# A change to a kernel

A Trainium2 kernel in raw Bass. Each change is traced through the code before it is run; then its result is given, and at the end why.

## The inputs

From the reference program:

~~~python
kernel_name = 'mk_adaln_d2_jaxref_r4_989a66'
~~~

The reference program's inputs, by name, type and shape:

~~~text
L0_attn_x: float32 [8, 1024, 256]
L0_attn_W_qkv: float32 [256, 768]
L0_attn_W_out: float32 [256, 256]
L0_ffn_w_gate: float32 [704, 256]
L0_ffn_w_up: float32 [704, 256]
L0_ffn_w_down: float32 [256, 704]
L0_c: float32 [8, 256]
L0_wmod: float32 [256, 1536]
L1_attn_W_in: float32 [1024, 256]
L1_attn_conv_w: float32 [512, 1, 4]
L1_attn_conv_b: float32 [512]
L1_attn_W_x: float32 [96, 512]
L1_attn_W_dt: float32 [512, 64]
L1_attn_b_dt: float32 [512]
L1_attn_log_A: float32 [512, 16]
L1_attn_D_param: float32 [512]
L1_attn_W_out: float32 [256, 512]
L1_attn_ln_w: float32 [256]
L1_attn_ln_b: float32 [256]
L1_ffn_base_W: float32 [256, 256]
L1_ffn_base_b: float32 [256]
L1_ffn_shared_A: float32 [16, 256]
L1_ffn_shared_B: float32 [256, 16]
L1_ffn_routed_A: float32 [6, 16, 256]
L1_ffn_routed_B: float32 [6, 256, 16]
L1_ffn_router_W: float32 [6, 256]
L1_ffn_router_b: float32 [6]
L1_c: float32 [8, 256]
L1_wmod: float32 [256, 1536]
~~~

## The kernel

This version passes the check below. Parts that the changes do not touch are left out, as marked.

~~~python
import math
from contextlib import ExitStack
import numpy as np
import concourse.bass as bass
from concourse import mybir
F32 = mybir.dt.float32
BF16 = mybir.dt.bfloat16
I32 = mybir.dt.int32
ALU = mybir.AluOpType
ACT = mybir.ActivationFunctionType
AX = mybir.AxisListType
P = 128
T, D = 1024, 256
KD = D // P
QT = T // P
NH, HD = 16, 16
CH = 512
CT = CH // P
HG = 4
NG = NH // HG
# ... lines 21 to 25 left out
NEDGE = T // EDGE
# ... lines 27 to 38 left out
    def times(self, n, c=0):
        if isinstance(self.base, int):
            return n * (self.base * self.unroll + self.k) + c
        assert n * self.k + c >= 0
        return self.base * (n * self.unroll) + (n * self.k + c)
# ... lines 44 to 50 left out
def wait(eng, sem, value):
    if not isinstance(value, int) or value > 0:
        eng.wait_ge(sem, value)
# ... lines 54 to 61 left out
def pipeline(eng, step, total, unroll, first, lag):
    for s in range(total + lag):
        step(At(s // unroll, unroll, s % unroll), s < total, s)
def setup(nc, A, S, K):
    sems = []
    with ExitStack() as local:
        def sb(name, shape, dt=F32):
            return local.enter_context(nc.sbuf_tensor(name, shape, dt))
        def sem(name):
            sems.append(nc.alloc_semaphore(name=name))
            return sems[-1]
        B = A["L0_c"].shape[0]
        psT = [local.enter_context(nc.psum_tensor(f"psT{i}", [P, 512], F32)) for i in range(4)]
        psM = local.enter_context(nc.psum_tensor("psM", [B, 3, 512], F32))
        ct = sb("ct", [P, 2, KD, B])
        sct = sb("sct", [P, 2, KD, B])
        wmod = sb("wmod", [P, 2, KD, 6 * D])
        mod = sb("mod_sb", [B, 2, 6, D])
        sgn = sb("sgn", [B, 2, 2, D])
# ... lines 81 to 84 left out
        al, alr, edge = sb("al", [P, P]), sb("alr", [P, 2, P]), sb("edge", [P, 2, T], BF16)
# ... lines 86 to 102 left out
        def _(pool):
# ... lines 104 to 116 left out
            pool.affine_select(out=q_edge, in_=q_edge, compare_op=ALU.is_ge, fill=0.0,
                               base=own - EDGE, pattern=[[1, T]], channel_multiplier=-EDGE).then_inc(edge_set, 1)
            pool.affine_select(out=k_edge, in_=k_edge, compare_op=ALU.is_ge, fill=0.0,
                               base=own, pattern=[[1, T]], channel_multiplier=-EDGE).then_inc(edge_set, 1)
            pool.wait_ge(edge_set, 4)
            pool.affine_select(out=k_edge, in_=k_edge, compare_op=ALU.is_ge, fill=0.0,
                               base=EDGE - 1 - own, pattern=[[-1, T]], channel_multiplier=EDGE).then_inc(edge_set, 1)
# ... lines 124 to 133 left out
        def _(pe):
# ... lines 135 to 146 left out
            for (l, v) in ((0, SA), (0, CA), (1, SB), (1, CB)):
                for k in range(KD):
                    if j >= 4:
                        pe.wait_ge(ev_done, j - 3)
                    pe.transpose(psT[j % 4][:, 0:B], mod[:, l, v, k * P:(k + 1) * P], K["ident"][0:B, 0:B]).then_inc(tr_done, 1)
                    j += 1
        @block.vector
        def _(dve):
# ... lines 155 to 168 left out
            for l in range(2):
# ... lines 170 to 180 left out
                dve.scalar_tensor_tensor(out=gates, in0=sgn[:, l, :, :], scalar=-1.0, in1=gates, op0=ALU.add, op1=ALU.mult).then_inc(mod_done, 1)
                dve.tensor_scalar(scales, scales, 1.0, None, ALU.add).then_inc(mod_done, 1)
            j = 0
            for name in ("sa0", "ca0", "sb1", "cb1"):
                for k in range(KD):
                    dve.wait_ge(tr_done, j + 1)
                    dve.tensor_copy(K[name][:, k, :], psT[j % 4][:, 0:B]).then_inc(ev_done, 1)
                    j += 1
    release(nc, sems)
def load_unit(sp, S, K, g, b):
    for j in range(NPROD):
        for dst, parts, off in ((K["QS"], Q_PARTS, 0), (K["KS"], K_PARTS, D)):
            src = S["parts"][parts[j], off + g * HG * HD:off + (g + 1) * HG * HD, bass.ds(b * T, T)]
            sp.dma_start(dst[j * HD:(j + 1) * HD, g, :, :], src.rearrange("(h c) t -> c h t", c=HD)).then_inc(S["unit_in"][g], 16)
    sp.dma_start(K["V"][:, g, :, :], S["v"][bass.ds(b * T, T), g * HG * VW:(g + 1) * HG * VW].rearrange("(t p) c -> p t c", p=P)).then_inc(S["unit_in"][g], 16)
def project_qkv(nc, A, S, K):
    sems = []
    with ExitStack() as local:
        def sb(name, shape, dt=F32):
            return local.enter_context(nc.sbuf_tensor(name, shape, dt))
        def ps(name, shape, dt=F32):
            return local.enter_context(nc.psum_tensor(name, shape, dt))
        def sem(name):
            sems.append(nc.alloc_semaphore(name="a_" + name))
            return sems[-1]
        B = A["L0_attn_x"].shape[0]
        total = B * T // CH
        U = 2
# ... lines 209 to 216 left out
        xn = sb("a_xn", [P, 2, CT, D])
        hT = sb("a_hT", [P, 2, KD, CH])
# ... lines 219 to 224 left out
        w_in, x_in = sem("w_in"), [sem("x_in0"), sem("x_in1")]
        st_done, mv_done, rs_step, rs_done = sem("st_done"), sem("mv_done"), sem("rs_step"), sem("rs_done")
# ... lines 227 to 230 left out
        stored, half_set, ones_set = [sem("stored0"), sem("stored1")], sem("half"), sem("ones")
        block = local.enter_context(nc.Block())
        def roles(at, front, s):
            return (at if front else None, *((at.back(lag) if s >= lag and (not isinstance(at.base, int) or s - lag < total) else None) for lag in (1, 2)))
        def chunks(eng, step):
            pipeline(eng, lambda at, front, s: step(*roles(at, front, s)), total, U, U + 1, 2)
        @block.sync
        def _(sp):
            sp.dma_start(wqkv[:, :, :], A["L0_attn_W_qkv"].rearrange("(k p) n -> p k n", p=P)).then_inc(w_in, 16)
            def load(at):
                sl = at.k % 2
                wait(sp, xn_done, at.times(1, -1))
                sp.dma_start(x[:, sl, :, :], xin[bass.ds(at.times(CH), CH), :].rearrange("(t p) d -> p t d", p=P)).then_inc(x_in[sl], 16)
            def step(f, g, c):
                if f is not None and g is None:
                    load(f)
                if f is not None and (not isinstance(f.base, int) or f.base * U + f.k + 1 < total):
                    load(At(f.base, U, f.k + 1))
# ... lines 249 to 252 left out
                if f is None and g is None:
                    for sl in range(2):
                        sp.wait_ge(stored[sl], 64)
                    load_unit(sp, S, K, 0, 0)
                if c is not None:
                    sl = c.k % 2
                    tokens = bass.ds(c.times(CH), CH)
                    wait_before(sp, lo_done, c.times(4, 4), passed)
                    for p in range(NPART):
                        sp.dma_start(S["parts"][p].rearrange("(m q) t -> q m t", q=P)[:, :, tokens],
                                     part[:, sl, p, :, :]).then_inc(stored[sl], 16)
                    wait(sp, v_done, c.times(1, 1))
                    sp.dma_start(S["v"][tokens, :].rearrange("(t p) d -> p t d", p=P),
                                 v[:, sl, :, :, :].rearrange("p t h c -> p t (h c)")).then_inc(stored[sl], 16)
            chunks(sp, step)
            for sl in range(2):
                sp.wait_ge(stored[sl], 64 * total // 2)
        @block.vector
        def _(dve):
# ... lines 272 to 276 left out
            def step(f, g, c):
                if g is not None:
# ... lines 279 to 282 left out
                    for k in range(KD):
                        last = dve.tensor_scalar(hT[:, sl, k, :], tp[:, k, :], K["ca0"][:, k, bass.ds(b, 1)],
                                                 K["sa0"][:, k, bass.ds(b, 1)], ALU.mult, ALU.add)
                    last.then_inc(hT_done, 1)
                if f is not None:
                    sl = f.k % 2
                    wait(dve, x_in[sl], f.over(2, 16, 16))
# ... lines 290 to 313 left out
        def _(pool):
            pool.wait_ge(half_set, 3)
            def step(f, g, c):
# ... lines 317 to 321 left out
                pool.tensor_tensor(rstd[:, sl, :], mv[:, sl, :, 1], eps[:, :], ALU.add).then_inc(rs_step, 1)
                pool.tensor_tensor(nmr[:, sl, :], mv[:, sl, :, 0], minus[:, :], ALU.mult).then_inc(rs_step, 1)
                wait(pool, rs_step, f.times(3, 2))
                pool.tensor_tensor(rstd[:, sl, :], rstd[:, sl, :], half[:, :], ALU.pow).then_inc(rs_step, 1)
                wait(pool, rs_step, f.times(3, 3))
# ... lines 327 to 329 left out
        def _(act):
# ... lines 331 to 337 left out
            def step(f, g, c):
                if c is not None:
                    sl = c.k % 2
                    wait(act, stored[sl], c.over(2, 64))
# ... lines 342 to 346 left out
                if f is not None:
# ... lines 348 to 350 left out
                    for t in range(CT):
                        last = act.activation(xn[:, sl, t, :], x[:, sl, t, :], ACT.Identity,
# ... lines 353 to 362 left out
        def _(pe):
            pe.wait_ge(w_in, 16)
            def step(f, g, c):
                if g is not None:
# ... lines 367 to 369 left out
                    for t in range(CT):
                        for k in range(KD):
                            last = pe.transpose(tp[:, k, t * P:(t + 1) * P], xn[:, sl, t, k * P:(k + 1) * P], K["ident"][:, :])
                    last.then_inc(tr_done, 1)
                if c is not None:
                    sl = c.k % 2
                    wait(pe, hT_done, c.times(1, 1))
                    for m in range(4):
                        wait(pe, rest_done, c.times(4, m - 3))
                        for k in range(KD):
                            last = pe.matmul(qk[:, m, :], wqkv[:, k, m * P:(m + 1) * P], hT[:, sl, k, :],
# ... lines 381 to 383 left out
                    for t in range(CT):
                        for k in range(KD):
                            last = pe.matmul(vp[:, t, :], hT[:, sl, k, t * P:(t + 1) * P], wqkv[:, k, 2 * D:3 * D],
# ... lines 387 to 399 left out
def attend(nc, A, S, K):
    sems = []
    with ExitStack() as local:
        def sb(name, shape, dt=F32):
            return local.enter_context(nc.sbuf_tensor(name, shape, dt))
        def ps(name, shape, dt=F32):
            return local.enter_context(nc.psum_tensor(name, shape, dt))
        def sem(name):
            sems.append(nc.alloc_semaphore(name="b_" + name))
            return sems[-1]
        B = A["L0_attn_x"].shape[0]
        NQ = HG * QT
        total = B * NG
# ... lines 413 to 416 left out
        Pr = sb("b_P", [P, 2, HG, T])
# ... lines 418 to 429 left out
        OT = sb("b_OT", [P, T])
# ... lines 431 to 434 left out
        pO = ps("b_pO", [P, T])
# ... lines 436 to 444 left out
        def units(eng, step):
            def at(n):
                return At(n // NG, NG, n % NG) if n < total else None
            step(at(0), None)
            step(at(1), None)
            for u in range(total):
# ... lines 451 to 453 left out
        def joined_before(m, u):
# ... lines 455 to 457 left out
            return At(n // NG, NG, n % NG) if n < total else None
        def turned_before(u):
            return None if u is None or is_first(u) else u.back(1)
        LAST = At(B - 1, NG, NG - 1)
# ... lines 462 to 470 left out
        def _(sp):
            for half in range(2):
                sp.sem_inc(o_st[half], 16)
            def load(m):
                wait(sp, pv_done, m.times(QT, -QT * (NG - 1)))
                load_unit(sp, S, K, m.k % NG, m.over(NG))
# ... lines 477 to 481 left out
            def store(u):
                if u.k % 2:
                    half, b = u.k % NG // 2, u.over(NG)
                    wait(sp, o_done, u.times(1, 1))
                    sp.dma_start(S["o"][bass.ds(b * T, T), half * P:(half + 1) * P].rearrange("(t p) c -> p t c", p=P),
                                 O[:, :, half * P:(half + 1) * P]).then_inc(o_st[half], 16)
            def step(m, u):
                if m is not None and (not isinstance(m.base, int) or m.base * NG + m.k + 1 < total):
                    load(At(m.base, NG, m.k + 1))
# ... lines 491 to 498 left out
            for half in range(2):
                sp.wait_ge(o_st[half], 16 * B + 16)
# ... lines 501 to 530 left out
        def _(pe):
            pe.wait_ge(alp_put, 16 * NPART * NG)
            def scores(u, j):
# ... lines 534 to 539 left out
                if place == G_AT + RING:
                    after = 2 if not isinstance(u.base, int) or u.base * NG + u.k + 1 < total else 1
# ... lines 542 to 631 left out
        def _(dve):
# ... lines 633 to 646 left out
            def step(m, u):
                turned = turned_before(u)
                for j, (qt, c, heads, w) in enumerate(MAXES):
                    if m is not None:
                        wait(dve, s_mm, m.times(NM, j + 1))
                        maxima = Gc[:, m.k % 2, c, :].rearrange("p (h t) -> p h t", t=QT)
                        if c == 0 and len(heads) == 1:
                            last = dve.tensor_tensor_reduce(out=pS[:, j % RING, 0:w], in0=pS[:, j % RING, 0:w], in1=K["mask_qk"][:, 0:w],
                                                            scale=-1.0, scalar=-MASKED, op0=ALU.add, op1=ALU.min, accum_out=maxima[:, heads[0], qt:qt + 1])
# ... lines 656 to 682 left out
def prepare(nc, A, S, K):
    sems = []
    with ExitStack() as local:
        def sb(name, shape, dt=F32):
            return local.enter_context(nc.sbuf_tensor("w_" + name, shape, dt))
        def sem(name):
            sems.append(nc.alloc_semaphore(name="w_" + name))
            return sems[-1]
# ... lines 691 to 698 left out
        ffn_in, turn_in, pads, q_step, q_done, tr, ev, bias_in = (sem(n) for n in ("ffn_in", "turn_in", "pads", "q_step", "q_done", "tr", "ev", "bias_in"))
# ... lines 700 to 755 left out
        def _(pe):
            pe.wait_ge(turn_in, 16 * (14 + KD * NQB))
            for j, (src, dst) in enumerate(turns):
# ... lines 759 to 763 left out
                pe.transpose(psT[j % 8][0:cols, 0:rows], src, K["ident"][0:rows, 0:rows]).then_inc(tr, 1)
        @block.scalar
        def _(act):
            for j, (src, dst) in enumerate(turns):
                rows, cols = src.shape
                act.wait_ge(tr, j + 1)
# ... lines 770 to 779 left out
        def _(dve):
# ... lines 781 to 788 left out
            for w, n in ((gate, KF * D), (up, KF * D), (down, KD * FF)):
# ... lines 790 to 798 left out
                chained(dve.tensor_tensor(v[:, 0:n], v[:, 0:n], e[:, 0:n], ALU.add))
# ... lines 800 to 804 left out
def feed_forward(nc, A, S, K):
    sems = []
    with ExitStack() as local:
        def sb(name, shape, dt=F32):
            return local.enter_context(nc.sbuf_tensor("c_" + name, shape, dt))
        def ps(name, shape):
            return local.enter_context(nc.psum_tensor("c_" + name, shape, F32))
        def sem(name):
            sems.append(nc.alloc_semaphore(name="c_" + name))
            return sems[-1]
        B = A["L0_attn_x"].shape[0]
        total, U, FIRST = B * QT, 2 * QT, 12
        LAGS = LAG_E, LAG_N, LAG_D, LAG_B, LAG_H, LAG_Q, LAG_C, LAG_O, LAG_S, LAG_V = 1, 2, 3, 5, 6, 7, 8, 9, 10, 11
        XS, OS = 16, 4
# ... lines 819 to 821 left out
        o, oT, x = sb("o", [P, OS, D]), sb("oT", [P, 2, KD, P]), sb("x", [P, XS, D])
        gated, xn, h = sb("gated", [P, 2, D]), sb("xn", [P, 2, D]), sb("h", [P, 2, D])
# ... lines 824 to 832 left out
        p_tr, p_wo, p_gu, p_hT, p_dn = ps("tr", [P, 2, KD, P]), ps("wop", [P, D]), ps("gu", [P, 3 * 512]), ps("hT", [P, 2, 512]), ps("dn", [P, D])
        w_in, m_in, gb_in, t_in = sem("w_in"), [sem("m_in0"), sem("m_in1")], [sem("gb_in0"), sem("gb_in1")], [sem(f"t_in{i}") for i in range(4)]
        o_tr, oT_done, wo_mm, gated_d, x1_done = sem("o_tr"), sem("oT"), sem("wo_mm"), sem("gated"), sem("x1")
        st_done, mv_done, rs_step, rs_done, xn_done, h_step, h_done, half_s = (sem(n) for n in ("st", "mv", "rs_step", "rs", "xn", "h_step", "h", "half"))
# ... lines 837 to 839 left out
        h_tr, hqT_d, dn_mm, og_d, x2_d = sem("h_tr"), sem("hqT"), sem("dn_mm"), sem("outg"), sem("x2")
        sum_d, neg_d, var_d = sem("x2_sum"), sem("x2_neg"), sem("x2_var")
        stored, passed = [sem(f"stored{i}") for i in range(XS)], sem("passed")
# ... lines 843 to 845 left out
        def run(eng, step):
            def wrapped(at, front, s):
                n = at.base * U + at.k if isinstance(at.base, int) else None
                step(at if front else None, *(at.back(lag) if s >= lag and (n is None or n - lag < total) else None for lag in LAGS))
            pipeline(eng, wrapped, total, U, FIRST, LAG_V)
        @block.sync
        def _(sp):
            sp.dma_start(w_o[:, :, :], A["L0_attn_W_out"].rearrange("(k p) n -> p k n", p=P)).then_inc(w_in, 16)
            def load(n):
                if n.k % QT == 0:
                    wait(sp, h_done, n.times(1, -QT))
                    sp.dma_start(mrow[:, n.k // QT % 2, :, :].rearrange("p v d -> p (v d)"),
                                 S["mod"][bass.ds(n.over(QT), 1), 0, GA:GB, :].rearrange("b v d -> b (v d)").to_broadcast([P, 3 * D])).then_inc(m_in[n.k // QT % 2], 16)
                wait(sp, o_tr, n.times(1, 1 - OS))
                sp.dma_start(o[:, n.k % OS, :], S["o"][bass.ds(n.times(P), P), :]).then_inc(t_in[n.k % 4], 16)
                wait(sp, stored[n.k % XS], n.over(XS, 16))
                wait(sp, var_d, n.times(1, 1 - XS))
                sp.dma_start(x[:, n.k % XS, :], xin[bass.ds(n.times(P), P), :]).then_inc(t_in[n.k % 4], 16)
            def step(a, e, n_, d, b, h_, q, c, o_, s_, v_):
                if a is not None:
                    n = None if not isinstance(a.base, int) else a.base * U + a.k
                    if n == 0:
                        load(a)
                        load(At(a.base, U, a.k + 1))
                    if n is None or n + 2 < total:
                        load(At(a.base, U, a.k + 2))
# ... lines 872 to 875 left out
                if o_ is not None:
                    wait(sp, x2_d, o_.times(1, 1))
                    sp.dma_start(S["x2"][bass.ds(o_.times(P), P), :], x[:, o_.k % XS, :]).then_inc(stored[o_.k % XS], 16)
            run(sp, step)
            for i in range(XS):
                sp.wait_ge(stored[i], 16 * total // XS)
# ... lines 882 to 929 left out
        def _(act):
            act.wait_ge(half_s, 4)
            def step(a, e, n_, d, b, h_, q, c, o_, s_, v_):
# ... lines 933 to 945 left out
                if n_ is not None:
                    wait(act, rs_done, n_.times(1, 1))
                    wait(act, h_step, n_.times(1, -1))
                    act.activation(xn[:, n_.k % 2, :], x[:, n_.k % XS, :], ACT.Identity, bias=nmr[:, n_.k % 2, :], scale=rstd[:, n_.k % 2, :]).then_inc(xn_done, 1)
# ... lines 950 to 962 left out
                if v_ is not None:
                    n = v_.base * U + v_.k
                    wait(act, neg_d, v_.times(1, 1))
                    act.activation(unread[:, n % 2, :], x[:, n % XS, :], ACT.Square, bias=K["x2_neg"][:, n:n + 1], scale=1.0 / 16.0, accum_out=K["x2_var"][:, n:n + 1]).then_inc(var_d, 1)
                if s_ is not None:
# ... lines 968 to 970 left out
                    act.activation(unread[:, n % 2, :], x[:, n % XS, :], ACT.Copy, accum_out=x2_sum[:, n % 2, :]).then_inc(sum_d, 1)
            run(act, step)
        @block.gpsimd
        def _(pool):
# ... lines 975 to 977 left out
            def step(a, e, n_, d, b, h_, q, c, o_, s_, v_):
# ... lines 979 to 982 left out
                if n_ is not None:
# ... lines 984 to 986 left out
                    pool.tensor_tensor(h[:, sl, :], xn[:, sl, :], row(n_, CB), ALU.mult).then_inc(h_step, 1)
                    wait(pool, h_step, n_.times(1, 1))
                    pool.tensor_tensor(h[:, sl, :], h[:, sl, :], row(n_, SB), ALU.add).then_inc(h_done, 1)
                if d is not None:
                    sl = d.k % 2
                    wait(pool, xm_d, d.times(1, 1))
                    pool.tensor_tensor(xv[:, sl, :], xv[:, sl, :], xe[:, sl, :], ALU.add).then_inc(xt_d, 1)
# ... lines 994 to 998 left out
                if o_ is not None:
                    wait(pool, og_d, o_.times(1, 1))
                    pool.tensor_tensor(x[:, o_.k % XS, :], x[:, o_.k % XS, :], out_g[:, o_.k % 2, :], ALU.add).then_inc(x2_d, 1)
                if e is not None:
# ... lines 1003 to 1005 left out
                    pool.tensor_tensor(rstd[:, sl, :], mv[:, sl, 1:2], eps[:, :], ALU.add).then_inc(rs_step, 1)
                    pool.tensor_tensor(nmr[:, sl, :], mv[:, sl, 0:1], minus[:, :], ALU.mult).then_inc(rs_step, 1)
                    wait(pool, rs_step, e.times(3, 2))
                    pool.tensor_tensor(rstd[:, sl, :], rstd[:, sl, :], half[:, :], ALU.pow).then_inc(rs_step, 1)
                    wait(pool, rs_step, e.times(3, 3))
                    pool.tensor_tensor(nmr[:, sl, :], nmr[:, sl, :], rstd[:, sl, :], ALU.mult).then_inc(rs_done, 1)
                if a is not None:
                    wait(pool, gated_d, a.times(1, 1))
                    pool.tensor_tensor(x[:, a.k % XS, :], x[:, a.k % XS, :], gated[:, a.k % 2, :], ALU.add).then_inc(x1_done, 1)
            run(pool, step)
        @block.vector
        def _(dve):
            def step(a, e, n_, d, b, h_, q, c, o_, s_, v_):
# ... lines 1019 to 1068 left out
                if e is not None:
                    wait(dve, x1_done, e.times(1, 1))
                    dve.bn_stats(st[:, se, :], x[:, e.k % XS, :]).then_inc(st_done, 1)
# ... lines 1072 to 1080 left out
                if h_ is not None:
                    wait(dve, hm_d, h_.times(1, 1))
                    dve.scalar_tensor_tensor(out=hv[:, sh, :], in0=he[:, sh, :], scalar=ROUND, in1=hv[:, sh, :], op0=ALU.add, op1=ALU.add).then_inc(ht_d, 1)
# ... lines 1084 to 1087 left out
DN, NS, DR, TAPS = 512, 16, 64, 4
# ... lines 1089 to 1104 left out
def state_space(nc, A, S, K):
    sems = []
    with ExitStack() as local:
        def sb(name, shape, dt=F32):
            return local.enter_context(nc.sbuf_tensor("d_" + name, shape, dt))
        def ps(name, shape):
            return local.enter_context(nc.psum_tensor("d_" + name, shape, F32))
        def sem(name):
            sems.append(nc.alloc_semaphore(name="d_" + name))
            return sems[-1]
        B = A["L0_attn_x"].shape[0]
        total, U = B * T // CH, 2 * T // CH
# ... lines 1117 to 1119 left out
        x, h1, xnT, h1e = sb("x", [P, CT, D]), sb("h1", [P, CT, D]), sb("xnT", [P, KD, CH]), sb("h1e", [P, CT, D])
        st, mv, rstd, nmr, half = sb("st", [P, CT, 6]), sb("mv", [P, CT, 2]), sb("rstd", [P, CT]), sb("nmr", [P, CT]), sb("half", [P, B * QT])
        rstd_x, nmr_x = sb("rstd_x", [P, B * QT]), sb("nmr_x", [P, B * QT])
        eps, minus, sixteen, growth, v_max = sb("eps", [P, B * QT]), sb("minus", [P, CT]), sb("sixteen", [P, B * QT]), sb("growth", [P, 1]), sb("v_max", [P, 1])
# ... lines 1124 to 1136 left out
        y, dA, pC, pf = ps("y", [P, NQB, CH]), ps("dA", [P, 2, CH]), ps("C", [P, CH]), ps("f", [P, CH])
        w_in, const, set_up, x_in, e_in, m_in = sem("w_in"), sem("const"), sem("set_up"), sem("x_in"), sem("e_in"), [sem("m_in0"), sem("m_in1")]
        g_in = [sem("g_in0"), sem("g_in1")]
        stat, rs_step, rs, xn1, h_mul, h1_d, xn2, h1_st, passed = (
            sem(n) for n in ("stat", "rs_step", "rs", "xn1", "h_mul", "h1", "xn2", "h1_st", "passed"))
        front_mm, act_read, carried, silu_u, silu_z = (sem(n) for n in ("front_mm", "act_read", "carried", "silu_u", "silu_z"))
        hi_d, rest_d, mid_d, lo_d, mid_put = (sem(n) for n in ("hi", "rest", "mid", "lo", "mid_put"))
        exp_d, dt_d, dtu_d = (sem(n) for n in ("exp", "dt", "dtu"))
        b_st, b_in, cn_in = sem("b_st"), [sem("b_in0"), sem("b_in1")], [sem(f"cn_in{j}") for j in range(CR)]
        dtuT_mm, dtuT_put, bt_mm, bt_put, staged, turned_b = (sem(n) for n in ("dtuT_mm", "dtuT_put", "bt_mm", "bt_put", "staged", "turned_b"))
# ... lines 1147 to 1153 stand in the diff
        def roles(at, is_front, s):
            f = at if s < total and is_front else None
            return f, *((at.back(lag) if s >= lag and (not isinstance(at.base, int) or s - lag < total) else None) for lag in (1, 2, 3))
        def product(c, n):
            return dBu[:, c.times(NS, n) % BS, :, :]
        def before(at, n):
            return at.times(NS * MD, MD * (n - BS) + MD)
        def run(eng, *turns):
            def step(at, is_front, s):
                f, q, c, e = roles(at, is_front, s)
# ... lines 1164 to 1171 left out
            pipeline(eng, step, total, U, U, 3)
        @block.sync
        def _(sp):
# ... lines 1175 to 1182 left out
            def tokens(at):
                return bass.ds(at.times(CH), CH)
            def tiles(t):
                return t.rearrange("(t p) d -> p t d", p=P)
            def spread_b(at, g):
                rows = S["bs"][g * BG:(g + 1) * BG, tokens(at)]
                sp.dma_start(Bn[:, g % 2, :, :], rows.rearrange("(o n) t -> o n t", o=1).to_broadcast([P, BG, CH])).then_inc(b_in[g % 2], 16)
            def spread_c(at, j):
# ... lines 1191 to 1193 left out
                sp.dma_start(Cn[:, slot, :], S["bs"][row:row + 1, tokens(at)].to_broadcast([P, CH])).then_inc(cn_in[slot], 16)
            def load(f):
                if f.k % 2 == 0:
                    wait_before(sp, h1_d, f.times(1, -2), passed)
                    sp.dma_start(mrow[:, f.k // 2 % 2, SA:CA + 1, :].rearrange("p v d -> p (v d)"),
                                 S["mod"][bass.ds(f.over(2), 1), 1, SA:CA + 1, :].rearrange("b v d -> b (v d)").to_broadcast([P, 2 * D])).then_inc(m_in[f.k // 2 % 2], 16)
                wait_before(sp, front_mm, f.times(NF, TR + KD - NF), passed)
                sp.dma_start(x[:, :, :], tiles(S["x2"][tokens(f), :])).then_inc(x_in, 16)
# ... lines 1202 to 1204 left out
            def step(at, is_front, s):
                f, q, c, e = roles(at, is_front, s)
                for n in range(NS):
                    if n == 0 and f is not None:
                        load(f)
# ... lines 1210 to 1215 left out
                    if n == 8 and f is not None:
                        wait(sp, h1_d, f.times(1, 1))
                        sp.dma_start(tiles(S["r"][tokens(f), :]), h1[:, :, :]).then_inc(h1_st, 16)
                    if n == 10 and q is not None:
                        wait(sp, act_read, q.times(NF, WX + 1))
                        sp.dma_start(S["bs"][:, tokens(q)], xb[DR:DR + 2 * NS, :]).then_inc(b_st, 16)
                if q is not None:
                    wait(sp, b_st, q.times(16, 16))
                    for j in range(CR - 1):
                        spread_c(q, j)
                    for g in range(2):
                        if c is not None:
                            wait(sp, dBu_d, c.times(2 * NPB, MADE[NS - BG + BG * g]))
                        spread_b(q, g)
# ... lines 1230 to 1239 stand in the diff
                    wait(sp, ag_d, f.times(2, -4))
                    sp.dma_start(mrow[:, f.k // 2 % 2, GA, :], S["mod"][bass.ds(f.over(2), 1), 1, GA, :].to_broadcast([P, D])).then_inc(g_in[f.k // 2 % 2], 16)
            pipeline(sp, step, total, U, U, 3)
            sp.wait_ge(stored, 16 * total)
        @block.tensor
        def _(pe):
            pe.wait_ge(set_up, 1)
            def spread_c(c, n):
                if n in POOL_C:
                    return
# ... lines 1250 to 1280 left out
            def turn_step(c):
                wait(pe, dtu_d, c.times(1, 1))
                wait_before(pe, yz_d, c.times(1, 0), passed)
# ... lines 1284 to 1315 left out
            def output(e, j):
                if isinstance(e.base, int) and e.base * U + e.k + 2 >= total:
                    pe.wait_ge(act_read, NF * total)
                else:
                    wait(pe, act_read, e.times(NF, 2 * NF + (GT if j else CV + MD)))
                wait(pe, ag_d, e.times(2, j))
                wait(pe, yz_d, e.times(1, 1))
                wait(pe, e_in, e.times(16, 16))
                for t in (2 * j, 2 * j + 1):
                    p = pf[:, t % 2 * D:t % 2 * D + D]
                    pe.matmul(p, K["ident"][:, :], h1e[:, t, :], start=True, stop=False)
                    for i in range(NQB):
                        last = pe.matmul(p, dtu[:, e.k % 2, i, t * P:(t + 1) * P], K["w_outT"][:, i, :], start=False, stop=(i == NQB - 1))
                last.then_inc(out_mm, 1)
            def bank(q, i):
                wait(pe, act_read, q.times(NF, i))
                if i == WX:
                    wait(pe, ag_d, q.times(2, -3))
                if i == GT:
                    wait(pe, ag_d, q.times(2, -2))
                return pf[:, :]
            def turn(f, k):
                wait(pe, xn2, f.times(1, 1))
# ... lines 1339 to 1375 left out
        def _(act):
# ... lines 1377 to 1429 left out
            def normalise(f, j, tiles):
                if 0 in tiles:
                    if j == 0:
                        wait(act, sx, 1 if f.base == 0 and f.k == 0 else 2)
                        wait(act, x_in, f.times(16, 16))
                    else:
                        wait(act, rs, f.times(1, 1))
                        wait(act, h_mul, f.times(1, 1))
                        wait(act, h1_d, f.times(1, 1))
                src = x if j == 0 else h1
                for t in tiles:
# ... lines 1441 to 1443 left out
                if CT - 1 in tiles:
                    last.then_inc(xn1 if j == 0 else xn2, 1)
# ... lines 1446 to 1475 left out
            def gate(q, m):
                p = bank(q, GT + m)
                if m == 0:
                    wait(act, yz_d, q.times(1, -1))
# ... lines 1480 to 1508 left out
            def last_gate(c):
                if isinstance(c.base, int) and c.base * U + c.k == total - 1:
# ... lines 1511 to 1524 left out
        def _(pool):
# ... lines 1526 to 1548 left out
            pool.tensor_tensor(rstd_x[:, :], K["x2_var"][:, :], eps[:, :], ALU.add).then_inc(sx_step, 1)
# ... lines 1550 to 1556 left out
            def scale_bias(f):
                wait(pool, stat, f.times(2, 2))
                wait(pool, xn2, f.times(1, 0))
                pool.tensor_tensor(rstd[:, :], mv[:, :, 1], eps[:, 0:CT], ALU.add).then_inc(rs_step, 1)
                pool.tensor_tensor(nmr[:, :], mv[:, :, 0], minus[:, :], ALU.mult).then_inc(rs_step, 1)
                wait(pool, rs_step, f.times(3, 2))
                pool.tensor_tensor(rstd[:, :], rstd[:, :], half[:, 0:CT], ALU.pow).then_inc(rs_step, 1)
                wait(pool, rs_step, f.times(3, 3))
                pool.tensor_tensor(nmr[:, :], nmr[:, :], rstd[:, :], ALU.mult).then_inc(rs, 1)
            def scale_bias_first(f):
                scale_bias(f)
                if f.base == 0 and f.k == 0:
                    scale_bias_x(slice(CT, B * QT), 1)
            def modulate(f):
                wait(pool, m_in[f.k // 2 % 2], f.over(4, 16, 16))
                wait(pool, xn1, f.times(1, 1))
                pool.tensor_tensor(x[:, :, :], x[:, :, :], row(f, CA), ALU.mult).then_inc(h_mul, 1)
# ... lines 1574 to 1587 stand in the diff
                dve.memset(t[:, :], value).then_inc(const, 1)
            for i in range(3):
                dve.tensor_copy(pick[32 * i:32 * i + 32, :], K["ident_bf"][0:32, 0:32]).then_inc(const, 1)
            for i in range(NQB):
                dve.tensor_copy(eye[i * QB:(i + 1) * QB, :], K["ident"][0:QB, 0:QB]).then_inc(const, 1)
            dve.wait_ge(w_in, 16 * 7)
            dve.wait_ge(const, 10 + NQB)
            dve.tensor_scalar(b_dt[:, :, :], b_dt[:, :, :], -1.0, V_MAX, ALU.mult, ALU.add).then_inc(const, 1)
            for m in range(MD):
                dve.tensor_scalar(diag[:, m, :], eye[:, :], Dp[:, m, :], None, ALU.mult).then_inc(const, 1)
                for j in range(TAPS):
# ... lines 1599 to 1602 left out
            def scan(c, e, n):
# ... lines 1604 to 1609 left out
                for m in range(MD):
# ... lines 1611 to 1617 left out
                    dve.tensor_tensor_scan(h[:, n % HS, m, :], decays, products, start, ALU.mult, ALU.add).then_inc(scanned, 1)
# ... lines 1619 to 1629 left out
            def stats(f):
                wait(dve, h1_d, f.times(1, 1))
                wait(dve, stat, f.times(2))
                for t in range(CT):
                    last = dve.bn_stats(st[:, t, :], h1[:, t, :])
                last.then_inc(stat, 1)
                wait(dve, stat, f.times(2, 1))
                wait_before(dve, rs, f.times(1), passed)
                for t in range(CT):
                    last = dve.bn_aggr(mv[:, t, :], st[:, t, :])
                last.then_inc(stat, 1)
# ... lines 1641 to 1656 left out
            def gate_y(e):
# ... lines 1658 to 1660 left out
                dve.tensor_tensor(dtu[:, e.k % 2, :, :], y[:, :, :], z[:, e.k % 2, :, :], ALU.mult).then_inc(yz_d, 1)
            def gate_out(e, j):
                wait(dve, g_in[e.k // 2 % 2], e.over(4, 16, 16))
                wait(dve, out_mm, e.times(2, j + 1))
                dve.tensor_tensor(h1e[:, 2 * j:2 * j + 2, :], pf[:, :].rearrange("p (t d) -> p t d", d=D), row(e, GA, 2), ALU.mult).then_inc(ag_d, 1)
# ... lines 1666 to 1672 left out
NHW = NA + 1
def experts(nc, A, S, K):
    sems = []
    with ExitStack() as local:
        def sb(name, shape, dt=F32):
            return local.enter_context(nc.sbuf_tensor("e_" + name, shape, dt))
        def ps(name, shape):
            return local.enter_context(nc.psum_tensor("e_" + name, shape, F32))
        def sem(name):
            sems.append(nc.alloc_semaphore(name="e_" + name))
# ... lines 1683 to 1692 stand in the diff
        rb = sb("rb", [P, NE])
        lg, mx, ex, sm, g = sb("lg", [P, CT, NE]), sb("mx", [P, CT]), sb("ex", [P, 2, CT, NE]), sb("sm", [P, CT]), sb("g", [P, CT, 2 * NE])
        top, pair, rep, wsum, w = sb("top", [P, CT, 8]), sb("pair", [P, CT, 8]), sb("rep", [P, CT, 2 * NE]), sb("wsum", [P, CT]), sb("w", [P, CT, NE])
# ... lines 1696 to 1702 stand in the diff
        NSOFT, NPICK = 3, 11
        LAG_G, LAG_D, LAG_C = 1, 2, 3
        def chunks(step):
            for s in range(total + LAG_C):
                step(*(s - lag if 0 <= s - lag < total else None for lag in (0, LAG_G, LAG_D, LAG_C)))
        def tiles(t, n):
            return t.unsqueeze(2).to_broadcast([P, CT, n])
        @block.sync
        def _(sp):
# ... lines 1712 to 1720 stand in the diff
            def step(f, g_, d, c):
# ... lines 1722 to 1730 stand in the diff
            chunks(step)
            for i in range(XS):
                sp.wait_ge(stored[i], 16 * total // XS)
        @block.tensor
        def _(pe):
            def step(f, g_, d, c):
                if c is not None:
                    wait(pe, hw_d, 2 * c + 2)
                    wait(pe, hwT_d, c)
                    for t in range(CT):
                        last = pe.transpose(p_hw[0:NHW, t * P:(t + 1) * P], hw[:, c % 2, t, :], K["ident"][:, :])
                    last.then_inc(hw_tr, 1)
                if g_ is not None:
                    wait(pe, xn_d, g_ + 1)
                    wait(pe, hT_d, g_)
                    for k in range(KD):
                        for t in range(CT):
                            last = pe.transpose(p_tr[:, k, t * P:(t + 1) * P], xn[:, g_ % 2, t, k * P:(k + 1) * P], K["ident"][:, :])
                    last.then_inc(tr_d, 1)
                if c is not None:
                    wait(pe, hwT_d, c + 1)
                    wait(pe, og_d, c)
                    for t in range(CT):
                        for k in range(KD):
                            pe.matmul(p_o[:, t, :], hT[:, c % HS_, k, t * P:(t + 1) * P], K["baseT"][:, k, :], start=(k == 0), stop=False)
                        last = pe.matmul(p_o[:, t, :], hwT[:, c % 2, t * P:(t + 1) * P], K["bcatT"][0:NHW, :], start=False, stop=True)
                    last.then_inc(o_mm, 1)
                if g_ is not None:
                    wait(pe, hT_d, g_ + 1)
                    wait(pe, hw_d, 2 * g_ - 2)
                    for t in range(CT):
                        for k in range(KD):
                            last = pe.matmul(p_a[:, g_ % 2, t, 0:NA + NE], hT[:, g_ % HS_, k, t * P:(t + 1) * P], K["acatT"][:, k, :], start=(k == 0), stop=(k == KD - 1))
                    last.then_inc(a_mm, 1)
            chunks(step)
        @block.scalar
        def _(act):
            def step(f, g_, d, c):
# ... lines 1769 to 1773 left out
                    wait(act, o_mm, c - 1)
                    act.activation(hwT[:, c % 2, :], p_hw[0:NHW, :], ACT.Copy).then_inc(hwT_d, 1)
                if f is not None:
                    sl = f % 2
                    wait(act, rs, f + 1)
                    wait(act, tr_d, f - 1)
                    for t in range(CT):
                        last = act.activation(xn[:, sl, t, :], x[:, f % XS, t, :], ACT.Identity, bias=nmr[:, sl, t:t + 1], scale=rstd[:, sl, t:t + 1])
                    last.then_inc(xn_d, 1)
            chunks(step)
# ... lines 1784 to 1793 stand in the diff
                    wait(pool, stat, 2 * f + 2)
                    wait(pool, xn_d, f - 1)
                    pool.tensor_tensor(rstd[:, sl, :], mv[:, sl, :, 1], eps[:, :], ALU.add).then_inc(rs_step, 1)
                    pool.tensor_tensor(nmr[:, sl, :], mv[:, sl, :, 0], minus[:, :], ALU.mult).then_inc(rs_step, 1)
                    wait(pool, rs_step, 3 * f + 2)
                    pool.tensor_tensor(rstd[:, sl, :], rstd[:, sl, :], half[:, :], ALU.pow).then_inc(rs_step, 1)
                    wait(pool, rs_step, 3 * f + 3)
                    pool.tensor_tensor(nmr[:, sl, :], nmr[:, sl, :], rstd[:, sl, :], ALU.mult).then_inc(rs, 1)
# ... lines 1802 to 1809 stand in the diff
            for t, value in ((half, -0.5), (eps, EPS), (minus, -1.0)):
                dve.memset(t[:, :], value).then_inc(const, 1)
            for sl in range(2):
                dve.memset(hw[:, sl, :, NA:NHW], 1.0).then_inc(const, 1)
            dve.memset(g[:, :, NE:], -1.0).then_inc(const, 1)
            dve.memset(pair[:, :, 2:8], -1.0).then_inc(const, 1)
            dve.memset(lg[:, :, :], 0.0).then_inc(const, 1)
            dve.wait_ge(rb_in, 16)
            dve.wait_ge(const, 8)
            def step(f, g_, d, c):
                done = 0
                def picked(ins):
                    nonlocal done
                    done += 1
                    ins.then_inc(soft2, 1)
# ... lines 1825 to 1831 stand in the diff
                    wait(dve, a_mm, d + 1)
                    wait(dve, ex_d, d)
                    dve.tensor_tensor(lg[:, :, :], p_a[:, d % 2, :, NA:NA + NE], rb[:, :].unsqueeze(1).to_broadcast([P, CT, NE]), ALU.add).then_inc(soft, 1)
                    wait(dve, hw_tr, d - 1)
                    dve.tensor_copy(hw[:, d % 2, :, 0:RK], p_a[:, d % 2, :, 0:RK]).then_inc(hw_d, 1)
                    wait(dve, soft, NSOFT * d + 1)
                    dve.tensor_reduce(mx[:, :], lg[:, :, :], AX.X, ALU.max).then_inc(soft, 1)
                if f is not None:
                    for t in range(2, CT):
                        last = dve.bn_stats(st[:, f % 2, t, :], x[:, f % XS, t, :])
                    last.then_inc(stat, 1)
                if d is not None:
                    wait(dve, soft, NSOFT * d + 2)
                    dve.tensor_tensor(lg[:, :, :], lg[:, :, :], tiles(mx[:, :], NE), ALU.subtract).then_inc(soft, 1)
                if f is not None:
                    wait(dve, stat, 2 * f + 1)
                    wait(dve, rs, f - 1)
                    for t in range(CT):
                        last = dve.bn_aggr(mv[:, f % 2, t, :], st[:, f % 2, t, :])
                    last.then_inc(stat, 1)
                if d is not None:
                    wait(dve, ex_d, d + 1)
                    picked(dve.tensor_reduce(sm[:, :], ex[:, d % 2, :, :], AX.X, ALU.add))
# ... lines 1855 to 1857 left out
                    picked(dve.tensor_tensor(g[:, :, 0:NE], ex[:, d % 2, :, :], tiles(sm[:, :], NE), ALU.mult))
                if g_ is not None:
                    b = g_ // 2
                    wait(dve, tr_d, g_ + 1)
                    wait(dve, o_mm, g_ - HS_ + 1)
                    dve.tensor_scalar(hT[:, g_ % HS_, 0, :], p_tr[:, 0, :], K["cb1"][:, 0, b:b + 1], K["sb1"][:, 0, b:b + 1], ALU.mult, ALU.add)
# ... lines 1864 to 1870 left out
                if g_ is not None:
                    dve.tensor_scalar(hT[:, g_ % HS_, 1, :], p_tr[:, 1, :], K["cb1"][:, 1, b:b + 1], K["sb1"][:, 1, b:b + 1], ALU.mult, ALU.add).then_inc(hT_d, 1)
                if d is not None:
# ... lines 1874 to 1880 left out
                    picked(dve.tensor_reduce(wsum[:, :], w[:, :, :], AX.X, ALU.add))
                    pick_wait()
                    picked(dve.tensor_scalar(wsum[:, :], wsum[:, :], 1e-6, None, ALU.add))
# ... lines 1884 to 1886 left out
                    picked(dve.tensor_tensor(w[:, :, :], w[:, :, :], tiles(wsum[:, :], NE), ALU.mult))
# ... lines 1888 to 1890 left out
                if c is not None:
                    wait(dve, g_in[c // 2 % GS], c // 2 // GS * 16 + 16)
                    wait(dve, o_mm, c + 1)
                    wait(dve, out_d, c - 1)
                    dve.tensor_tensor(og[:, c % 2, :, :], p_o[:, :, :], gate[:, c // 2 % GS, :].unsqueeze(1).to_broadcast([P, CT, D]), ALU.mult).then_inc(og_d, 1)
            chunks(step)
    release(nc, sems)
INPUTS = ["L0_attn_x", "L0_attn_W_qkv", "L0_attn_W_out", "L0_ffn_w_gate", "L0_ffn_w_up", "L0_ffn_w_down", "L0_c", "L0_wmod",
          "L1_attn_W_in", "L1_attn_conv_w", "L1_attn_conv_b", "L1_attn_W_x", "L1_attn_W_dt", "L1_attn_b_dt", "L1_attn_log_A",
          "L1_attn_D_param", "L1_attn_W_out", "L1_attn_ln_w", "L1_attn_ln_b", "L1_ffn_base_W", "L1_ffn_base_b", "L1_ffn_shared_A",
          "L1_ffn_shared_B", "L1_ffn_routed_A", "L1_ffn_routed_B", "L1_ffn_router_W", "L1_ffn_router_b", "L1_c", "L1_wmod"]
def build(nc, A, out):
# ... lines 1903 to 1909 stand in the diff
            return {n: stack.enter_context(nc.sbuf_tensor(n, shape, dt)) for n, (shape, dt) in shapes.items()}
        K = kept(ctx, {"ident": ([P, P], F32), "ident_bf": ([P, P], BF16),
                       "sa0": ([P, KD, B], F32), "ca0": ([P, KD, B], F32), "sb1": ([P, KD, B], F32), "cb1": ([P, KD, B], F32)})
        with ExitStack() as rows:
            K.update(kept(rows, {"mask_qk": ([P, CH], F32), "mask_bf": ([P, P], BF16), "QS": ([P, NG, HG, T], BF16), "KS": ([P, NG, HG, T], BF16), "V": ([P, NG, QT, HG * VW], F32), "alp": ([P, NPART, P], BF16)}))
            S["unit_in"] = [nc.alloc_semaphore(name=f"unit_in{g}") for g in range(NG)]
            S["alp_put"] = nc.alloc_semaphore(name="alp_put")
            setup(nc, A, S, K)
            project_qkv(nc, A, S, K)
            attend(nc, A, S, K)
        K.update(kept(ctx, {"w_inT": ([P, KD, 2 * DN], F32), "w_xT": ([P, MD, DR + 2 * NS], F32), "w_dtT": ([DR, DN], F32), "w_outT": ([P, MD, D], F32),
                            "baseT": ([P, KD, D], F32), "acatT": ([P, KD, NA + NE], F32), "bcatT": ([NHW, D], F32)}))
        K.update(kept(ctx, {"x2_neg": ([P, B * QT], F32), "x2_var": ([P, B * QT], F32)}))
# ... lines 1923 to 1928 left out
def alibi_rows():
    slopes = np.array([2.0 ** (-8.0 * (h + 1) / NH) for h in range(NH)], dtype=np.float32).astype(np.float64)
    return (-slopes[:, None] * (np.arange(T) - T // 2)[None, :]).reshape(NH * QT, P).astype(np.float32)
def kernel(**inputs):
# ... lines 1933 to 1941 left out
    for name, a in given.items():
        arrays[f"in_{name}_dram"] = a
        A[name] = nc.dram_tensor(f"in_{name}_dram", a.shape, _mybir.dt.from_np(a.dtype), kind="ExternalInput").ap()
# ... lines 1945 to 1948 left out
~~~

## The check

Each version is built for the chip and then run in the instruction-level simulator with its race detector on. The run must end, and the outputs must be finite and agree with the reference within bounds. A version can fail by a data race, a semaphore race, a deadlock, NaN or inf, wrong values, a read of memory that it has not written, or a refusal by the build. The simulator fills memory that was never written with NaN and refuses most reads of bytes that still belong to an earlier tile.

## Change 1, to the kernel above

~~~diff
--- before.py
+++ after.py
@@ -1147,7 +1147,7 @@
         c_mm, dA_d, dBu_d, scanned, last_put, hC_dve, hC_pool, y0_mm, y_mm = (
             sem(n) for n in ("c_mm", "dA", "dBu", "scanned", "last_put", "hC_dve", "hC_pool", "y0_mm", "y_mm"))
         sx_step, sx = sem("sx_step"), sem("sx")
-        yz_d, out_mm, ag_d, stored = sem("yz"), sem("out_mm"), sem("ag"), sem("stored")
+        yz_d, out_mm, ag_d, x2_in, x3_d, stored = sem("yz"), sem("out_mm"), sem("ag"), sem("x2_in"), sem("x3"), sem("stored")
         block = local.enter_context(nc.Block())
         def row(at, v, n=CT):
             return mrow[:, at.k // 2 % 2, v, :].unsqueeze(1).to_broadcast([P, n, D])
@@ -1230,10 +1230,13 @@
                         if g == 0:
                             spread_c(q, CR - 1)
                 if e is not None:
-                    wait(sp, ag_d, e.times(2, 2))
-                    sp.dma_start(tiles(S["a3"][tokens(e), :]), h1e[:, :, :]).then_inc(stored, 16)
+                    wait(sp, xn2, min(total, e.times(1, 4)))
+                    wait(sp, h1_st, 16 * min(total, e.times(1, 4)))
+                    sp.dma_start(h1[:, :, :], tiles(S["x2"][tokens(e), :])).then_inc(x2_in, 16)
+                    wait(sp, x3_d, e.times(1, 1))
+                    sp.dma_start(tiles(S["x3"][tokens(e), :]), h1[:, :, :]).then_inc(stored, 16)
                 if c is not None:
-                    wait(sp, stored, c.times(16))
+                    wait(sp, x3_d, c.times(1))
                     wait(sp, h1_st, c.times(16, 16))
                     sp.dma_start(h1e[:, :, :], tiles(S["r"][tokens(c), :])).then_inc(e_in, 16)
                 if f is not None and f.k % 2 == 0:
@@ -1574,14 +1577,19 @@
                 wait(pool, h_mul, f.times(1, 1))
                 wait(pool, xn2, f.times(1, 0))
                 wait(pool, h1_st, f.times(16))
+                wait(pool, stored, f.times(16, -48))
                 pool.tensor_tensor(h1[:, :, :], x[:, :, :], row(f, SA), ALU.add).then_inc(h1_d, 1)
             def step_input(q):
                 wait(pool, dt_d, q.times(1, 1))
                 wait(pool, silu_u, q.times(1, 1))
                 wait(pool, out_mm, q.times(2, -2))
                 pool.tensor_tensor(dtu[:, q.k % 2, :, :], dt[:, q.k % 2, :, :], u[:, :, :], ALU.mult).then_inc(dtu_d, 1)
+            def finish(e):
+                wait(pool, x2_in, e.times(16, 16))
+                wait(pool, ag_d, e.times(2, 2))
+                pool.tensor_tensor(h1[:, :, :], h1[:, :, :], h1e[:, :, :], ALU.add).then_inc(x3_d, 1)
             run(pool, unit,
-                ({}, {14: step_input}, {6: modulate, 9: scale_bias_first}))
+                ({15: finish}, {14: step_input}, {6: modulate, 9: scale_bias_first}))
         @block.vector
         def _(dve):
             for t, value in ((half, -0.5), (eps, EPS), (minus, -1.0), (sixteen, 16.0), (growth, GROWTH), (v_max, V_MAX)):
@@ -1683,10 +1691,9 @@
             return sems[-1]
         B = A["L0_attn_x"].shape[0]
         total = B * T // CH
-        XS, HS_, GS, AS = 8, 4, 4, 4
+        XS, HS_, GS = 8, 4, 4
         out = S["out"]
         gate = sb("gate", [P, GS, D])
-        a = sb("a3", [P, AS, CT, D])
         x, xn, hT = sb("x", [P, XS, CT, D]), sb("xn", [P, 2, CT, D]), sb("hT", [P, HS_, KD, CH])
         st, mv, rstd, nmr, half = sb("st", [P, 2, CT, 6]), sb("mv", [P, 2, CT, 2]), sb("rstd", [P, 2, CT]), sb("nmr", [P, 2, CT]), sb("half", [P, CT])
         eps, minus = sb("eps", [P, CT]), sb("minus", [P, CT])
@@ -1696,7 +1703,7 @@
         hw, hwT, og = sb("hw", [P, 2, CT, NHW]), sb("hwT", [NHW, 2, CH]), sb("og", [P, 2, CT, D])
         p_tr, p_a, p_hw, p_o = ps("tr", [P, KD, CH]), ps("a", [P, 2, CT, P]), ps("hwp", [P, CH]), ps("o", [P, CT, D])
         rb_in, const, x_in, g_in = sem("rb_in"), sem("const"), [sem(f"x_in{i}") for i in range(XS)], [sem(f"g_in{i}") for i in range(GS)]
-        x3_d, stat, rs_step, rs, xn_d, tr_d, hT_d, a_mm = (sem(n) for n in ("x3", "stat", "rs_step", "rs", "xn", "tr", "hT", "a_mm"))
+        stat, rs_step, rs, xn_d, tr_d, hT_d, a_mm = (sem(n) for n in ("stat", "rs_step", "rs", "xn", "tr", "hT", "a_mm"))
         soft, ex_d, soft2, hw_d, hw_tr, hwT_d, o_mm, og_d, out_d = (sem(n) for n in ("soft", "ex", "soft2", "hw", "hw_tr", "hwT", "o_mm", "og", "out"))
         stored = [sem(f"stored{i}") for i in range(XS)]
         block = local.enter_context(nc.Block())
@@ -1712,9 +1719,7 @@
             sp.dma_start(rb[:, :], A["L1_ffn_router_b"].rearrange("(o e) -> o e", o=1).to_broadcast([P, NE])).then_inc(rb_in, 16)
             def load(n):
                 wait(sp, stored[n % XS], n // XS * 16)
-                sp.dma_start(x[:, n % XS, :, :], S["x2"][n * CH:(n + 1) * CH, :].rearrange("(t p) d -> p t d", p=P)).then_inc(x_in[n % XS], 16)
-                wait(sp, x3_d, n - AS + 1)
-                sp.dma_start(a[:, n % AS, :, :], S["a3"][n * CH:(n + 1) * CH, :].rearrange("(t p) d -> p t d", p=P)).then_inc(x_in[n % XS], 16)
+                sp.dma_start(x[:, n % XS, :, :], S["x3"][n * CH:(n + 1) * CH, :].rearrange("(t p) d -> p t d", p=P)).then_inc(x_in[n % XS], 16)
                 if n % 2 == 0:
                     wait(sp, og_d, n - 2 * (GS - 1))
                     sp.dma_start(gate[:, n // 2 % GS, :], S["mod"][n // 2:n // 2 + 1, 1, GB, :].to_broadcast([P, D])).then_inc(g_in[n // 2 % GS], 16)
@@ -1722,9 +1727,8 @@
                 if f == 0:
                     load(0)
                     load(1)
-                    load(2)
-                if f is not None and f + 3 < total:
-                    load(f + 3)
+                if f is not None and f + 2 < total:
+                    load(f + 2)
                 if c is not None:
                     wait(sp, out_d, c + 1)
                     sp.dma_start(out[c * CH:(c + 1) * CH, :].rearrange("(t p) d -> p t d", p=P), x[:, c % XS, :, :]).then_inc(stored[c % XS], 16)
@@ -1784,10 +1788,6 @@
         @block.gpsimd
         def _(pool):
             pool.wait_ge(const, 8)
-            def join(n):
-                wait(pool, x_in[n % XS], n // XS * 32 + 32)
-                pool.tensor_tensor(x[:, n % XS, :, :], x[:, n % XS, :, :], a[:, n % AS, :, :], ALU.add).then_inc(x3_d, 1)
-            join(0)
             def step(f, g_, d, c):
                 if f is not None:
                     sl = f % 2
@@ -1802,8 +1802,6 @@
                 if c is not None:
                     wait(pool, og_d, c + 1)
                     pool.tensor_tensor(x[:, c % XS, :, :], x[:, c % XS, :, :], og[:, c % 2, :, :], ALU.add).then_inc(out_d, 1)
-                if f is not None and f + 1 < total:
-                    join(f + 1)
             chunks(step)
         @block.vector
         def _(dve):
@@ -1825,7 +1823,7 @@
                 def pick_wait():
                     wait(dve, soft2, NPICK * d + done)
                 if f is not None:
-                    wait(dve, x3_d, f + 1)
+                    wait(dve, x_in[f % XS], f // XS * 16 + 16)
                     for t in range(2):
                         dve.bn_stats(st[:, f % 2, t, :], x[:, f % XS, t, :])
                 if d is not None:
@@ -1903,7 +1901,7 @@
     B = A["L0_attn_x"].shape[0]
     S = {"out": out.rearrange("b t d -> (b t) d")}
     for name, shape, dt in (("mod", [B, 2, 6, D], F32), ("parts", [NPART, 2 * D, B * T], BF16), ("v", [B * T, NH * VW], F32),
-                            ("o", [B * T, D], F32), ("x2", [B * T, D], F32), ("a3", [B * T, D], F32), ("r", [B * T, D], F32), ("bs", [2 * NS, B * T], F32)):
+                            ("o", [B * T, D], F32), ("x2", [B * T, D], F32), ("x3", [B * T, D], F32), ("r", [B * T, D], F32), ("bs", [2 * NS, B * T], F32)):
         S[name] = nc.dram_tensor("scratch_" + name, shape, dt, kind="Internal").ap()
     with ExitStack() as ctx:
         def kept(stack, shapes):
~~~

### Trace

1. The hunks, in order.
- `state_space` semaphores: `x2_in` and `x3` are added; `stored` stays.
- `state_space` sync, `e` branch: the store of `h1e` to `a3` becomes a load of `S["x2"]` into `h1`, a wait on `x3_d`, and a store of `h1` to `S["x3"]`. In the `c` branch the wait before the `h1e` load changes from `stored` to `x3_d`.
- `state_space` pool: `modulate` gains `wait(pool, stored, f.times(16, -48))`; `finish(e)` is new, at turn 15.
- `experts` allocation: `a` and `AS` go; semaphore `x3_d` goes.
- `experts` sync: one load per chunk from `x3`; the prefetch distance falls from 3 to 2.
- `experts` pool: `join` goes. `experts` vector: the statistics wait on `x_in` directly.
- `build`: DRAM scratch `a3` is renamed `x3`.

2. Names and operands. `finish` is a `tensor_tensor` on the pool with `h1` and `h1e`, both `[P, CT, D]` F32 tensors in SBUF, so no PSUM operand reaches that engine. `S["x3"]` is declared in `build`, written in `state_space` and read in `experts`; `sp.wait_ge(stored, 16 * total)` at the end of the sync program covers all of its writes. No printed line still uses `S["a3"]`. Space falls in `experts` and does not grow in `state_space`.

3. Indices. `pipeline` builds `At(s // unroll, unroll, s % unroll)`, so every base is an integer, `times` returns plain integers and `min(total, ...)` is legal. At step s the roles are f = s, q = s-1, c = s-2, e = s-3. U is `2 * T // CH` = 4.

4. First trip of the new sync code, s = 3, e = 0, f = 3. The waits are `xn2 >= 4` and `h1_st >= 64`: `normalise(f, 1)` of chunk 3 has read `h1`, and the store of chunk 3 to `r` has landed. The DVE's `bn_stats` reads of `h1` come before `stat`, which the pool awaits before `rs`, which ACT awaits before `xn2`. All readers of the old `h1` are therefore ordered before the load of x2 chunk 0.

5. Can the pool reach `finish(0)` while SP sits at `wait(sp, x3_d, 1)`? The turn dispatch at lines 1164 to 1171 is left out; the argument order, with `step_input(q)` second and `modulate(f)` third, fits the first dictionary taking e. In that order turn 15 follows 6, 9 and 14. `finish` needs `x2_in >= 16`, issued just before SP's wait, and `ag_d >= 2`. `bank` waits for `ag_d` at 2q-3 and 2q-2, which for q = e+2 are 2e+1 and 2e+2, so both gates of e belong to this same step. What SP still holds back, the x3 store, the `h1e` load for c and, for even f, the `mrow` load, serves later steps. The printed lines show no cycle.

6. Middle trip, f = 4. `modulate` overwrites `h1` after `stored >= 64 - 48 = 16`, which is completion of the x3 store of e = 0, issued at s = 3. In general the wait at f is for 16(f-3), completion of chunk f-4, issued one step earlier. At s = 4 SP's next load into `h1` waits for `xn2 >= 5`; that follows `h1_d` of chunk 4, which follows the pool's wait on `stored`. While there is an f, the earlier x3 store is ordered before the next load through this chain.

7. `h1e`. The next writer is SP's `r` load for c, after `x3_d >= c`. With c = e+1 that is the count after `finish(e)`, which has read `h1e` and itself waits for `ag_d`, after the PE's reads and the DVE's in-place writes. For c = 0 the value is 0 and the wait is skipped; nothing has used `h1e` yet. The old wait on `stored` protected the store that read `h1e`; that store is gone, so this replacement is sound for `h1e`.

8. Does the chain of step 6 also hold when f has run out? Take total = 8 as a small case; in this kernel total is 8 * 1024 // 512 = 16. At s = 7, f = 7 and e = 4: SP loads x2 chunk 4 into `h1`, waits for `x3_d >= 5`, and issues the x3 store, which reads `h1`; its completion would bring `stored` to 80. At s = 8 f is None and e = 5. The waits are `xn2 >= min(8, 9) = 8` and `h1_st >= 16 * 8 = 128`. Both were already met at s = 7, where the same two values were awaited. SP then issues the load of x2 chunk 5 into the same `h1`.

9. Is there another wait on `stored` between those two DMAs? The last `modulate`, f = 7, waits for 112 - 48 = 64, the store of e = 3, not e = 4. SP's own wait on `stored` in the `c` branch is the line the diff replaced by `wait(sp, x3_d, c.times(1))`; at s = 7, c = 5 and the value 5 says only that `finish(4)` has ended, which precedes the store. The printed waits of the q work at s = 8 are on `act_read`, `b_st` and `dBu_d`, none of which comes from the x3 store. Lines 1210 to 1215 are left out; they belong to code the diff does not alter, and no printed wait there names `stored`. The remaining `stored` wait is at the very end of the program.

10. Does sharing the SP queue order them? The Trainium skill's DMA page says that placing two DMAs on the same engine or queue is not a substitute for a completion wait. It does say an earlier descriptor has finished reading when a later one completes on one queue of one engine, but that is no completion order between the two whole DMAs: nothing orders descriptors across the 16 engines. Elsewhere the code waits explicitly before reusing a stored SBUF buffer, as `wait(sp, stored[n.k % XS], n.over(XS, 16))` in `feed_forward` does before the load into `x`. The read of `h1` by store 4 and the write of `h1` by load 5 are thus unordered. The same recurs for e = 6 and e = 7 at s = 9 and s = 10. For any larger total it happens in the last three steps.

11. `x2_in` counts: load e+1 is issued only after `x3_d >= e+1`, hence after the pool consumed load e, so the target 16(e+1) can be met only by its own increments.

12. `experts`. Each slot's `x_in` receives 16 per use, and the DVE waits for `f // XS * 16 + 16`. At f = 8, slot 0, the target is 32, and `load(8)` waits for `stored[0] >= 16`. ACT reads `x` after `rs`, and the pool after `og_d`; both follow the DVE's wait. Loads 0 and 1 and then f+2 cover 0 to total-1 once. `const` still reaches 8. No fault here.

13. Weighing. The steady state closes through the pool's `stored` wait, but that wait exists only where there is an f. In the drain, the `min(total, ...)` values are already satisfied, and the load overwrites `h1` with the preceding x3 store outstanding. This holds on every schedule as a missing order, and it is the only fault found. The forecast is a data race on `h1` between the x3 store and the following x2 load. The remaining doubt is whether the detector counts a read followed by a write on one DMA queue as ordered.

Verdict before the run: it fails with a data race (chance of passing: 14 in 100).

### Result

The version passed the check.

## Why change 1 passed

A near version deadlocked:

~~~text
DeadlockException: Deadlock detected!
simulate(): machine quiescent with 13 timeline(s) still parked — deadlock:
  Core 0: PL waits for SP, SP waits for PL.
  Core 0: PL is stuck at I-41146 (TensorTensor, kernel.py:1581): d_stored (Sem159) is 0 and must be >= 16. SP I-27523 (DMACopy, kernel.py:1237) would add 16, but comes 14 instructions after I-27497, where SP is stuck; 15 more instructions would add to it.
  Core 0: SP is stuck at I-27497 (DMACopy, kernel.py:1189): d_dBu (Sem145) is 36 and must be >= 38. PL I-41148 (TensorTensor, kernel.py:1548) would add 1, but comes 1 instruction after I-41146, where PL is stuck; 347 more instructions would add to it.
  Core 0: DVE is stuck at
~~~

From that version to this one:

~~~diff
--- before.py
+++ after.py
@@ -1578,5 +1578,5 @@
                 wait(pool, xn2, f.times(1, 0))
                 wait(pool, h1_st, f.times(16))
-                wait(pool, stored, f.times(16, -32))
+                wait(pool, stored, f.times(16, -48))
                 pool.tensor_tensor(h1[:, :, :], x[:, :, :], row(f, SA), ALU.add).then_inc(h1_d, 1)
             def step_input(q):
~~~

The easiest place to break is `wait(pool, stored, f.times(16, -48))`, because `h1` now serves both `modulate(f)` and the x2/x3 round trip of e = f-3.

At f = 3 the value is 0 and the wait is skipped. At f = 4 it is 16: the store of chunk 0, issued one step earlier. In the same step SP's load waits for `xn2` at `e.times(1, 4)`, after chunk f's own use of `h1`.

With `-32`, f = 3 needs 16, the store of chunk 0 in its own step. The message shows it: PL is stuck with d_stored 0, needing 16, while SP is stuck at I-27497 on d_dBu 36 of 38, which PL I-41148, after I-41146, would raise. Even past that, the store follows a load that waits for `xn2 >= 4`, which needs `modulate(3)`. The order of the code decides this.

In the drain no printed wait on `stored` stands between x3 store e and x2 load e+1. Likely what orders them is the ring. Both come from SP with the same `h1[:, :, :]` and `tiles(...)` shapes, so each partition falls on the same engine and ring, where the DMA page of the Trainium skill says descriptors start in order and a later completion implies the earlier read is finished. The pass does not name this pair.

On a chip. No chip run of this version is shown, and a pass in the simulator leaves that open.

The trace in hindsight. Step 10 went wrong. It reported the rule that an earlier descriptor "has finished reading when a later one completes on one queue of one engine", then dismissed it because "nothing orders descriptors across the 16 engines". It assumed without checking that the two DMAs could place one partition on different engines.

The printed lines show otherwise: `sp.dma_start(tiles(S["x3"][tokens(e), :]), h1[:, :, :])` and the next `sp.dma_start(h1[:, :, :], tiles(S["x2"][tokens(e), :]))` have 128 partitions as the slowest dimension on both sides, so k is 16 and the split is the same. The hazard is a write after a read, not a read after a write, for which that page does demand a semaphore. The explicit wait in `feed_forward` proves no need here.

Steps 8 and 9 were right that no printed wait on `stored` intervenes, but step 13 called the result a missing order on every schedule. Step 6 had the pool's wait right; it did not try a nearer lag.

To carry over. When a buffer is stored and then reloaded from one DMA queue with no semaphore wait between, check whether both transfers split the partitions over the engines alike and whether the hazard is only a write after a read. For a wait across roles, check that the instruction that raises its count does not itself wait, directly or through another engine, for work behind that wait; with `-32` the store in the same step did.
